# A change to a kernel

A Trainium2 kernel in Tile for eight cores. Each change is traced through the code before it is run; then its result is given, and at the end why.

## The inputs

From the reference program:

~~~python
kernel_name = 'mk_adj_ffn_d1_adj_r2_957d17'
_drawn_inputs = setup_float32
def setup_float32(seed: int=0):
    np.random.seed(seed)
    _w = jnp.asarray
    def _rec_inputs():
        import jax
        import jax.numpy as jnp
        _gk = jax.random.key(0)
        x = -0.0002928 + 1 * jax.random.normal(jax.random.fold_in(_gk, 1), (4096, 256), jnp.float32)
        _a = jax.random.bernoulli(jax.random.fold_in(_gk, 2), 0.000488281, (4096, 4096))
        _a = jnp.logical_or(_a, jnp.swapaxes(_a, -1, -2))
        _a = jnp.logical_or(_a, jnp.eye(4096, dtype=bool))
        _af = _a.astype(jnp.float32)
        _af = _af * jax.random.uniform(jax.random.fold_in(_gk, 3), (4096, 4096), jnp.float32, 0.05, 5.41998)
        adj = _af
        return (x, adj)
    x, adj = _rec_inputs()
    def _L0_gnn_setup():
        import jax, jax.numpy as jnp
        import numpy as np
        N = 4096
        D = 256
        EPS = 1e-12
        key = jax.random.key(0)
        k1, k2 = jax.random.split(key)
        cur = jax.random.normal(k1, (N, D), dtype=jnp.float32)
        incidence_m = jax.random.normal(k2, (N, N), dtype=jnp.float32)
        return {'cur': cur, 'incidence_m': incidence_m}
    _L0_gnn_all = _L0_gnn_setup()
    _L0_gnn_in = {k: v for k, v in _L0_gnn_all.items() if k in ()}
    del _L0_gnn_all
    def _L0_ffn_setup():
        import jax, jax.numpy as jnp
        import numpy as np
        D_MODEL = 256
        DFF = 1024
        E = 8
        K = 2
        B, N = (2, 1024)
        key = jax.random.key(0)
        ks = jax.random.split(key, 6)
        x = jax.random.normal(ks[0], (B, N, D_MODEL), dtype=jnp.float32)
        router_w = jax.random.normal(ks[1], (E, D_MODEL), dtype=jnp.float32) * 0.01
        lim1 = float(np.sqrt(6.0 / (D_MODEL + DFF)))
        w1_all = jax.random.uniform(ks[2], (E, DFF, D_MODEL), minval=-lim1, maxval=lim1, dtype=jnp.float32)
        w2_all = jax.random.uniform(ks[3], (E, D_MODEL, DFF), minval=-lim1, maxval=lim1, dtype=jnp.float32)
        b1_all = jax.random.normal(ks[4], (E, DFF), dtype=jnp.float32) * 0.01
        b2_all = jax.random.normal(ks[5], (E, D_MODEL), dtype=jnp.float32) * 0.01
        return {'x': x, 'router_w': router_w, 'w1_all': w1_all, 'b1_all': b1_all, 'w2_all': w2_all, 'b2_all': b2_all}
    _L0_ffn_all = _L0_ffn_setup()
    _L0_ffn_in = {k: v for k, v in _L0_ffn_all.items() if k in ('router_w', 'w1_all', 'b1_all', 'w2_all', 'b2_all')}
    del _L0_ffn_all
    return {'x': x, 'adj': adj, 'L0_ffn_router_w': _L0_ffn_in['router_w'], 'L0_ffn_w1_all': _L0_ffn_in['w1_all'], 'L0_ffn_b1_all': _L0_ffn_in['b1_all'], 'L0_ffn_w2_all': _L0_ffn_in['w2_all'], 'L0_ffn_b2_all': _L0_ffn_in['b2_all']}
def setup_float32(seed=0):
    import zlib
    import numpy as np
    out = dict(_drawn_inputs(seed))
    spreads = {}
    factors = {'L0_ffn_b1_all': 8.0, 'L0_ffn_b2_all': 8.0}
    for name, (base, spread) in spreads.items():
        noise = np.random.default_rng([zlib.crc32(name.encode()), seed]).standard_normal(out[name].shape)
        drawn = base * np.exp(spread * noise) if base else spread * noise
        out[name] = jnp.asarray(drawn.astype(out[name].dtype))
    for name, factor in factors.items():
        out[name] = (out[name] * factor).astype(out[name].dtype)
    return out
def setup_inputs():
    return {k: jnp.asarray(v).astype(jnp.bfloat16) for k, v in setup_float32(0).items()}
~~~

## The kernel

This version passes the check below.

~~~python
from concourse import mybir, bass
from concourse.libnrt import PhysicalAddress, logical_to_physical_core_id
from concourse.replica_groups import get_dma_mask_from_physical
from concourse.mybir import AluOpType as A, ActivationFunctionType as F, EngineType as ET
N_CORES = 8
GROUPS = [list(range(N_CORES))]
BF = mybir.dt.bfloat16
F32 = mybir.dt.float32
F16 = mybir.dt.float16
I32 = mybir.dt.int32
U32 = mybir.dt.uint32
AX = mybir.AxisListType.X
def input_shard_spec():
    c = ("core_a", "core_b", "hbm")
    return {
        "x": (c, None),
        "adj": (c, None),
        "L0_ffn_w1_all": (None, c, None),
        "L0_ffn_w2_all": (None, c, None),
    }
def kernel(tc, ins, outs):
    nc = tc.nc
    V, S, G, T = nc.vector, nc.scalar, nc.gpsimd, nc.tensor
    x, adj, rw = ins["x"], ins["adj"], ins["L0_ffn_router_w"]
    w1, b1, w2, b2 = (ins["L0_ffn_" + n] for n in ("w1_all", "b1_all", "w2_all", "b2_all"))
    out = outs[0]
    with tc.sbuf_pool(name="main", bufs=1) as P, \
            tc.manual_schedule(engines={ET.PE, ET.Activation, ET.DVE, ET.SP}):
        x_sb = P.tile([128, 2, 2, 256], BF, name="x_sb")
        xv = x[:, :].rearrange("(b p q) d -> b p (q d)", b=2, p=128, q=2)
        for b in range(2):
            nc.sync.dma_start(out=x_sb[:, b, :, :].rearrange("p q d -> p (q d)"), in_=xv[b])
        xt = x_sb[:].rearrange("p b q d -> p (b q) d")
        rwn = P.tile([8, 256], BF, name="rwn")
        nc.sync.dma_start(out=rwn[:], in_=rw[:, :])
        pid = nc.sync.partition_id()
        idf = P.tile([128, 128], F32, name="idf")
        idb = P.tile([128, 128], BF, name="idb")
        su = P.tile([128, 128], BF, name="su")
        ones = P.tile([128, 128], BF, name="ones")
        eps = P.tile([128, 1], F32, name="eps")
        V.memset(eps[:], 1e-5)
        dume = P.tile([128, 1], F32, name="dume")
        S.activation(dume[:], eps[:], F.Sqrt)
        V.memset(ones[:], 1.0)
        G.memset(idf[:], 1.0)
        G.affine_select(idf[:], idf[:], pattern=[[-1, 128]], base=0, channel_multiplier=1,
                        compare_op=A.is_equal, fill=0.0)
        iota_i = P.tile([128, 1024], I32, name="iota_i")
        iota_h = P.tile([128, 1024], F16, name="iota_h")
        iota8 = P.tile([128, 8], F32, name="iota8")
        sid_i = P.tile([128, 8], I32, name="sid_i")
        sid = P.tile([128, 8], F32, name="sid")
        W = 274
        cur_m = P.tile([128, 4, W], BF, name="cur_m")
        V.memset(cur_m[:, :, 256:W], 1.0)
        V.tensor_copy(idb[:], idf[:])
        st1 = P.tile([128, 4, 6], F32, name="st1")
        mv1 = P.tile([128, 4, 2], F32, name="mv1")
        r1 = P.tile([128, 4], F32, name="r1")
        sd1 = P.tile([128, 4], F32, name="sd1")
        xr = P.tile([128, 4, 8], F32, name="xr")
        with tc.psum_pool(name="pps", bufs=1) as PP:
            xT = P.tile([128, 4, 2, 128], BF, name="xT")
            for h in range(2):
                xp = PP.tile([128, 2, 2, 128], BF, name="xp", bufs=2)
                for t in range(2):
                    for k in range(2):
                        T.transpose(xp[:, t, k, :], xt[:, 2 * h + t, k * 128:(k + 1) * 128], idb[:])
                S.copy(xT[:, 2 * h:2 * h + 2, :, :], xp[:])
            rwT = P.tile([128, 2, 8], BF, name="rwT")
            rp = PP.tile([128, 2, 8], BF, name="rp")
            for k in range(2):
                T.transpose(rp[:, k, :], rwn[:, k * 128:(k + 1) * 128], idb[0:8, 0:8])
            S.copy(rwT[:], rp[:])
            xq = PP.tile([128, 5, 8], F32, name="xq")
            for k in range(2):
                T.matmul(xq[:, 4, :], lhsT=ones[:], rhs=rwT[:, k, :], start=k == 0, stop=k == 1)
            for t in range(4):
                for k in range(2):
                    T.matmul(xq[:, t, :], lhsT=xT[:, t, k, :], rhs=rwT[:, k, :], start=k == 0, stop=k == 1)
            nmr = P.tile([128, 4], F32, name="nmr")
            ms = P.tile([128, 4, 8], F32, name="ms")
            xrr = P.tile([128, 4, 8], F32, name="xrr")
            xqs = P.tile([128, 5, 8], F32, name="xqs")
            for t in range(4):
                V.bn_stats(st1[:, t, :], xt[:, t, :])
            for t in range(4):
                V.bn_aggr(mv1[:, t, :], st1[:, t, :])
            S.activation(sd1[:], mv1[:, :, 1], F.Sqrt, bias=eps[:])
            S.copy(xqs[:], xq[:])
            V.reciprocal(r1[:], sd1[:])
            V.scalar_tensor_tensor(nmr[:], mv1[:, :, 0], -1.0, r1[:], op0=A.mult, op1=A.mult)
            for t in (0, 1):
                S.activation(cur_m[:, t, 0:256], xt[:, t, :], F.Identity, scale=r1[:, t:t + 1], bias=nmr[:, t:t + 1])
            V.tensor_tensor(ms[:], mv1[:, :, 0:1].to_broadcast([128, 4, 8]),
                            xqs[:, 4, :].unsqueeze(1).to_broadcast([128, 4, 8]), op=A.mult)
            V.tensor_scalar(cur_m[:, 2, 0:256], xt[:, 2, :], mv1[:, 2, 0:1], r1[:, 2:3], op0=A.subtract, op1=A.mult)
            V.tensor_tensor(xr[:], xqs[:, 0:4, :], ms[:], op=A.subtract)
            V.tensor_scalar(cur_m[:, 3, 0:256], xt[:, 3, :], mv1[:, 3, 0:1], r1[:, 3:4], op0=A.subtract, op1=A.mult)
            V.tensor_tensor(xrr[:], xr[:], r1[:].unsqueeze(2).to_broadcast([128, 4, 8]), op=A.mult)
            V.tensor_copy(cur_m[:, :, 257:265], xrr[:])
            V.tensor_tensor(cur_m[:, :, 265:273], xrr[:], cur_m[:, :, 257:265], op=A.subtract)
        cur = P.tile([128, 8, 4, W], BF, name="cur")
        wmine = P.tile([128, 8, 512], BF, name="wmine")
        wall = [P.tile([128, 8, 512], BF, name="wall%d" % e) for e in range(8)]
        with tc.collective(replica_groups=GROUPS, shared_outs=[cur[:]], sems=1, stream="cur") as cc:
            inc = cc.remote_dma_broadcast_einops(
                cur[:].rearrange("p r t f -> p r (t f)"), cur_m[:].rearrange("p t f -> p (t f)"),
                remote_sem=cc.sems[0], repeat="R p f -> S p R f")
            cc.wait_inc(cc.sems[0], inc, acquire=[cur[:]])
        G.affine_select(su[:], ones[:], pattern=[[1, 128]], base=0, channel_multiplier=-1,
                        compare_op=A.is_gt, fill=0.0)
        G.iota(iota_i[:], pattern=[[1, 1024]], base=0, channel_multiplier=0)
        G.tensor_copy(iota_h[:], iota_i[:])
        G.tensor_copy(iota8[:], iota_i[:, 0:8])
        G.iota(sid_i[:], pattern=[[128, 8]], base=0, channel_multiplier=1)
        G.tensor_copy(sid[:], sid_i[:])
        xc = P.tile([128, 2, 1536], BF, name="xc")
        ytmp = [P.tile([128, 2, 512], BF, name="ytmp%d" % i) for i in range(2)]
        G.memset(xc[:, :, 1024:1536], 0.0)
        for i in range(2):
            G.memset(ytmp[i][:], 0.0)
        bT = P.tile([128, 80], F32, name="bT")
        x2 = P.tile([128, 4, 256], F32, name="x2")
        xln = P.tile([128, 4, 256], BF, name="xln")
        m12 = P.tile([128, 2, 4, 8], F32, name="m12")
        mr = P.tile([128, 2, 4, 8], BF, name="mr")
        tv = P.tile([128, 4, 8], F32, name="tv")
        ti = P.tile([128, 4, 8], U32, name="ti")
        tf = P.tile([128, 4, 2], F32, name="tf")
        rs2 = P.tile([128, 4], F32, name="rs2")
        gts = P.tile([128, 4, 8], BF, name="gts")
        s01 = P.tile([128, 2, 4], F32, name="s01")
        cch = P.tile([128, 3, 4], F32, name="cch")
        offs = P.tile([128, 8], F32, name="offs")
        offi = P.tile([1, 16], I32, name="offi")
        with tc.sbuf_pool(name="gnn", bufs=1) as Q, tc.psum_pool(name="gps", bufs=1) as PG:
            adj_sb = [None] * 4
            adj_v = adj[:, :].rearrange("(b p q) j -> b q p j", b=2, p=128, q=2)
            def load_adj(t, cs=(0, 1)):
                if adj_sb[t] is None:
                    adj_sb[t] = Q.tile([128, 4096], BF, name="adj", bufs=3)
                return [nc.sync.dma_start(out=adj_sb[t][:, c * 2048:(c + 1) * 2048],
                                          in_=adj_v[t // 2, t % 2, :, c * 2048:(c + 1) * 2048]) for c in cs]
            w1n = Q.tile([128, 8, 256], BF, name="w1n")
            w2n = Q.tile([128, 2, 1024], BF, name="w2n")
            bn = Q.tile([80, 128], BF, name="bn")
            mk = [Q.tile([128, 4096], BF, name="mk", bufs=2) for t in range(4)]
            inc = [Q.tile([128, 4096], BF, name="inc", bufs=2) for t in range(4)]
            cn = [Q.tile([128, 2], F32, name="cn%d" % t) for t in range(4)]
            sc = [Q.tile([128, 1], F32, name="sc%d" % t) for t in range(4)]
            incT = [None] * 4
            ag = [None] * 4
            x2T = [None] * 4
            CW = 1024
            def cnt(t, c):
                sl = slice(c * 2048, (c + 1) * 2048)
                r = V.tensor_scalar(mk[t][:, sl], adj_sb[t][:, sl], 0.0, 1e-24 if c == 0 else cn[t][:, 0:1],
                                    op0=A.is_gt, op1=A.add, accum_out=cn[t][:, c:c + 1])
                if c == 1:
                    S.activation(sc[t][:], cn[t][:, 1:2], F.Sqrt)
                return r
            def scale(t, c):
                sl = slice(c * CW, (c + 1) * CW)
                if c % 2 == 0:
                    V.tensor_scalar(inc[t][:, sl], adj_sb[t][:, sl], sc[t][:], None, op0=A.mult)
                else:
                    S.activation(inc[t][:, sl], adj_sb[t][:, sl], F.Copy, scale=sc[t][:])
            def add(t, c):
                sl = slice(c * CW, (c + 1) * CW)
                V.tensor_tensor(inc[t][:, sl], inc[t][:, sl], mk[t][:, sl], op=A.add)
            def tr(t, c):
                if c == 0:
                    incT[t] = Q.tile([128, 16, 128, 2], BF, name="incT", bufs=2)
                sl = slice(c * CW, (c + 1) * CW)
                pt = PG.tile([128, 512], F32, name="pt", bufs=3)
                incf = inc[t][:, sl].bitcast(F32)
                for k in range(4):
                    T.transpose(pt[:, k * 128:(k + 1) * 128], incf[:, k * 128:(k + 1) * 128], idf[:])
                return pt
            def ev(t, c, pt):
                S.copy(incT[t][:, c * 4:(c + 1) * 4, :, :].rearrange("p k i q -> p (k i q)").bitcast(F32), pt[:])
            def mm(t, c):
                if c == 0:
                    ag[t] = PG.tile([128, 512], F32, name="ag", bufs=2)
                for n in range(8 * c, 8 * c + 8):
                    k, q = n // 2, n % 2
                    T.matmul(ag[t][:, 0:273], lhsT=incT[t][:, k, :, q],
                             rhs=cur[:, k // 2, (k % 2) * 2 + q, 0:273], start=n == 0, stop=n == 31)
            lgs = [None] * 4
            st2 = [None] * 4
            def ra(t):
                rd = Q.tile([128, 1], F32, name="rd", bufs=2)
                lg = Q.tile([128, 8], F32, name="lg", bufs=2)
                V.reciprocal(rd[:], ag[t][:, 256:257])
                V.scalar_tensor_tensor(lg[:], ag[t][:, 257:265], rd[:], xr[:, t, :], op0=A.mult, op1=A.add)
                V.scalar_tensor_tensor(x2[:, t, :], ag[t][:, 0:256], rd[:], xt[:, t, :], op0=A.mult, op1=A.add)
                V.scalar_tensor_tensor(lg[:], ag[t][:, 265:273], rd[:], lg[:], op0=A.mult, op1=A.add)
                lgs[t] = lg
            def rb(t):
                st = Q.tile([128, 6], F32, name="st2", bufs=2)
                mv = Q.tile([128, 2], F32, name="mv2", bufs=2)
                sd = Q.tile([128, 1], F32, name="sd2", bufs=2)
                V.bn_stats(st[:], x2[:, t, :])
                V.max(tv[:, t, :], lgs[t][:])
                V.bn_aggr(mv[:], st[:])
                V.max_index(ti[:, t, :], tv[:, t, :], lgs[t][:])
                S.activation(sd[:], mv[:, 1:2], F.Sqrt, bias=eps[:])
                st2[t] = (mv, sd)
            def rc_(t):
                mv, sd = st2[t]
                V.reciprocal(rs2[:, t:t + 1], sd[:])
                V.tensor_scalar(xln[:, t, :], x2[:, t, :], mv[:, 0:1], rs2[:, t:t + 1], op0=A.subtract, op1=A.mult)
            def bias_t():
                bp = PG.tile([128, 80], BF, name="bp", tag="sm", bufs=3)
                T.transpose(bp[:], bn[:], idb[0:80, 0:80])
                S.copy(bT[:], bp[:])
            def wtr(i, eng):
                wp = PG.tile([128, 1024], BF, name="wp", tag="sm", bufs=3)
                if i < 4:
                    for e in range(2):
                        for k in range(2):
                            T.transpose(wp[:, (2 * e + k) * 128:(2 * e + k + 1) * 128],
                                        w1n[:, 2 * i + e, k * 128:(k + 1) * 128], idb[:])
                    eng(wmine[:, 2 * i:2 * i + 2, :].rearrange("p e (f k two) -> p e k two f", k=2, two=2)[:, :, :, 0, :],
                        wp[:, 0:512].rearrange("p (e k f) -> p e k f", e=2, k=2))
                else:
                    g = i - 4
                    for k in range(8):
                        T.transpose(wp[:, k * 128:(k + 1) * 128], w2n[:, g, k * 128:(k + 1) * 128], idb[:])
                    eng(wmine[:, 4 * g:4 * g + 4, :].rearrange("p e (d k two) -> p e k two d", k=8, two=2)[:, :, :, 1, :],
                        wp[:].rearrange("p (k e d) -> p e k d", k=8, e=4))
            load_adj(0)
            load_adj(1, (0,))
            cl = cnt(0, 0)
            cnt(0, 1)
            late = load_adj(1, (1,))
            load_adj(2)
            nc.sync.dma_start(out=w1n[:], in_=w1[:, :, :].rearrange("e f d -> f e d"))
            nc.sync.dma_start(out=w2n[:], in_=w2[:, :, :].rearrange("(g e) d f -> (e d) g f", g=2))
            load_adj(3)
            nc.sync.dma_start(out=bn[0:64, :], in_=b1[:, :].rearrange("e (r f) -> (e r) f", f=128))
            nc.sync.dma_start(out=bn[64:80, :], in_=b2[:, :].rearrange("e (k f) -> (e k) f", f=128))
            tc.add_manual_dep(late[0].ins, cl.ins.name,
                              mybir.DependencyInfo(mybir.DependencyClass.Sync, mybir.DependencyReason.DATA),
                              reason="let the broadcast of cur go first")
            def front(t, h0=None, h1=None, h2=None, h3=None):
                scale(t, 1)
                scale(t, 3)
                scale(t, 0)
                add(t, 0)
                ev(t, 0, tr(t, 0))
                if h0:
                    h0()
                scale(t, 2)
                if t < 3:
                    cnt(t + 1, 0)
                add(t, 1)
                ev(t, 1, tr(t, 1))
                if h1:
                    h1()
                add(t, 2)
                ev(t, 2, tr(t, 2))
                if h2:
                    h2()
                add(t, 3)
                if t < 3:
                    cnt(t + 1, 1)
                ev(t, 3, tr(t, 3))
                if h3:
                    h3()
            def seq(*fs):
                def f():
                    for g in fs:
                        g()
                return f
            def M(t, c):
                return lambda: mm(t, c)
            def wt():
                with tc.collective(replica_groups=GROUPS, shared_outs=[w[:] for w in wall], sems=8,
                                   stream="w") as cc:
                    for e in range(8):
                        inc_ = cc.remote_dma_broadcast_einops(wall[e][:], wmine[:, e, :], remote_sem=cc.sems[e],
                                                              repeat="R p f -> S p R f")
                    for e in range(8):
                        cc.wait_inc(cc.sems[e], inc_, acquire=[wall[e][:]])
            wu = PG.tile([128, 128], F32, name="wu", tag="ag", bufs=2)
            def warm(n):
                return lambda: [T.matmul(wu[:], lhsT=ones[:], rhs=ones[:], start=True, stop=True) for _ in range(n)]
            def W_(i):
                return lambda: wtr(i, S.copy)
            def R(t):
                return lambda: ra(t)
            def RB(t):
                return lambda: rb(t)
            def RC(t):
                return lambda: rc_(t)
            front(0, warm(6), warm(6), warm(6), warm(6))
            mm(0, 0)
            mm(0, 1)
            mm(0, 2)
            front(1, M(0, 3), M(1, 0), seq(R(0), M(1, 1)), seq(RB(0), M(1, 2)))
            front(2, seq(RC(0), M(1, 3)), M(2, 0), seq(R(1), M(2, 1)), seq(RB(1), M(2, 2)))
            front(3, seq(RC(1), M(2, 3), W_(0)), seq(M(3, 0), W_(1)), seq(R(2), M(3, 1), W_(2)),
                  seq(RB(2), M(3, 2), W_(3)))
            RC(2)()
            mm(3, 3)
            wtr(4, S.copy)
            wtr(5, S.copy)
            wt()
            bias_t()
            wu2 = PG.tile([128, 128], F32, name="wu2", tag="pt", bufs=3)
            def warm2(n):
                for _ in range(n):
                    T.matmul(wu2[:], lhsT=ones[:], rhs=ones[:], start=True, stop=True)
            warm2(20)
            ra(3)
            rb(3)
            dum2 = Q.tile([128, 1], F32, name="dum2")
            S.activation(dum2[:], eps[:], F.Exp)
            i8 = iota8[:].unsqueeze(1).to_broadcast([128, 4, 8])
            V.tensor_copy(tf[:], ti[:, :, 0:2])
            rgt = Q.tile([128, 2, 4, 8], F32, name="rgt")
            for j in range(2):
                V.tensor_tensor(m12[:, j, :, :], i8, tf[:, :, j:j + 1].to_broadcast([128, 4, 8]), op=A.is_equal)
                V.tensor_tensor(rgt[:, j, :, :], i8, tf[:, :, j:j + 1].to_broadcast([128, 4, 8]), op=A.is_gt)
            V.tensor_tensor(mr[:, 0, :, :], m12[:, 0, :, :], m12[:, 1, :, :], op=A.add)
            V.tensor_tensor(mr[:, 1, :, :], rgt[:, 0, :, :], rgt[:, 1, :, :], op=A.add)
            tot = PG.tile([128, 2, 8], F32, name="tot", tag="sm", bufs=3)
            for t in range(4):
                T.matmul(tot[:], lhsT=ones[:], rhs=mr[:, :, t, :], start=t == 0, stop=t == 3)
            so = PG.tile([128, 4, 8], F32, name="so", tag="sm", bufs=3)
            T.matmul(so[:], lhsT=su[:], rhs=mr[:, 0, :, :], start=True, stop=False)
            for t in range(3):
                T.matmul(so[:, t + 1:4, :], lhsT=ones[:],
                         rhs=mr[:, 0, t, :].unsqueeze(1).to_broadcast([128, 3 - t, 8]), start=False, stop=False)
            for t in range(4):
                T.matmul(so[:], lhsT=ones[:], rhs=mr[:, 1, t, :].unsqueeze(1).to_broadcast([128, 4, 8]),
                         start=False, stop=t == 3)
            warm2(26)
            V.tensor_scalar(offi[0:1, 0:8], tot[0:1, 0, :], 1.0, None, op0=A.max)
            V.tensor_copy(offi[0:1, 8:16], tot[0:1, 1, :])
            jk = Q.tile([128, 2, 4, 8], F32, name="jk")
            V.tensor_tensor(jk[:], m12[:], so[:].unsqueeze(1).to_broadcast([128, 2, 4, 8]), op=A.mult)
            V.reduce_sum(s01[:], jk[:], axis=AX)
            V.tensor_tensor(cch[:, 2, :], s01[:, 0, :], s01[:, 1, :], op=A.add)
            V.tensor_tensor(cch[:, 1, :], s01[:, 0, :], s01[:, 1, :], op=A.subtract)
            S.activation(cch[:, 0, :], cch[:, 2, :], F.Copy, scale=-0.5)
            S.activation(cch[:, 1, :], cch[:, 1, :], F.Abs, scale=0.5)
            rc_(3)
            V.tensor_copy(offs[:], tot[:, 1, :])
        with tc.sbuf_pool(name="ffn", bufs=1) as Q:
            yT = Q.tile([128, 2, 1536], BF, name="yT")
            Pc = [Q.tile([128, 1024], BF, name="Pc%d" % t) for t in range(4)]
            PT = [Q.tile([128, 512], BF, name="PT%d" % s) for s in range(8)]
            gsl = Q.tile([128, 8], F32, name="gsl")
            o = [Q.tile([128, 256], BF, name="o%d" % b) for b in range(4)]
            oall = [Q.tile([128, 7, 256], BF, name="oall%d" % b) for b in range(4)]
            with tc.psum_pool(name="fps", bufs=1) as PF:
                gx = {}
                for h in range(2):
                    hs = slice(h * 512, (h + 1) * 512)
                    for t in (1, 2, 3):
                        ab = Q.tile([128, 512], F16, name="ab", bufs=6)
                        S.activation(ab[:], iota_h[:, hs], F.Abs, bias=cch[:, 0, t:t + 1])
                        gx[h, t] = ab
                    pb = Q.tile([128, 512], BF, name="pb", bufs=2)
                    V.tensor_scalar(Pc[0][:, hs], iota_h[:, hs], s01[:, 0, 0:1], None, op0=A.is_equal)
                    V.tensor_scalar(pb[:], iota_h[:, hs], s01[:, 1, 0:1], None, op0=A.is_equal)
                    V.tensor_tensor(Pc[0][:, hs], Pc[0][:, hs], pb[:], op=A.add)
                    for t in (1, 2, 3):
                        V.tensor_scalar(Pc[t][:, hs], gx[h, t][:], cch[:, 1, t:t + 1], None, op0=A.is_equal)
                    g2 = [PF.tile([128, 512], F32, name="gx", tag="ph", bufs=4) for k in range(2)]
                    for t in range(4):
                        for k in range(2):
                            T.matmul(g2[k][:], lhsT=xln[:, t, k * 128:(k + 1) * 128], rhs=Pc[t][:, hs],
                                     start=t == 0, stop=t == 3)
                    gx[h] = g2
                for h in range(2):
                    hs = slice(h * 512, (h + 1) * 512)
                    S.copy(xc[:, 0, hs], gx[h][0][:])
                    V.tensor_copy(xc[:, 1, hs], gx[h][1][:])
                _, cnt_r = nc.values_load_multi_w_load_instructions(
                    offi[0:1, 0:8], engines=[ET.PE, ET.Activation, ET.DVE], min_val=0, max_val=512,
                    skip_runtime_bounds_check_because="counts are clamped to 1..512")
                _, off_r = nc.values_load_multi_w_load_instructions(
                    offi[0:1, 8:16], engines=[ET.DVE], min_val=0, max_val=1024,
                    skip_runtime_bounds_check_because="offsets are at most 1024")
                reg = {}
                for nm, eng in (("T", T), ("S", S), ("V", V)):
                    for e in range(8):
                        r = eng.shape_register(e)
                        eng.move_shape([r], [[(1, cnt_r[e])]])
                        reg[nm, e] = r
                def dyn(ap, nm, e):
                    return ap.shape_from_register(reg[nm, e])
                xes = {0: xc}
                def xcopy(e):
                    xe = Q.tile([128, 2, 512], BF, name="xe", bufs=3)
                    V.tensor_copy(xe[:], xc[:, :, bass.ds(off_r[e], 512)])
                    xes[e] = xe
                def expert_a(e):
                    hT = Q.tile([128, 8, 512], BF, name="hT", bufs=2)
                    xe = xes[e]
                    for r in range(8):
                        ph = PF.tile([128, 512], F32, name="ph", bufs=4)
                        for k in range(2):
                            T.matmul(dyn(ph[:], "T", e), lhsT=wall[e][:, r, :].rearrange("p (f k two) -> p k two f", k=2, two=2)[:, k, 0, :],
                                     rhs=dyn(xe[:, k, 0:512], "T", e), start=k == 0, stop=k == 1)
                        bias = bT[:, e * 8 + r:e * 8 + r + 1]
                        if r % 2 == 0 or r == 5:
                            S.activation(dyn(hT[:, r, :], "S", e), dyn(ph[:], "S", e), F.Relu, bias=bias)
                        else:
                            V.tensor_scalar(dyn(hT[:, r, :], "V", e), dyn(ph[:], "V", e), bias, 0.0,
                                            op0=A.add, op1=A.max)
                    return hT
                def expert_b(e, hT):
                    yt = ytmp[e % 2]
                    for k in range(2):
                        py = PF.tile([128, 512], F32, name="py%d" % k, tag="py%d" % k, bufs=1)
                        for r in range(8):
                            T.matmul(dyn(py[:], "T", e),
                                     lhsT=wall[e][:].rearrange("p r (d c two) -> p c two (r d)", c=8, two=2)[
                                         :, r, 1, k * 128:(k + 1) * 128],
                                     rhs=dyn(hT[:, r, :], "T", e), start=r == 0, stop=r == 7)
                        bias = bT[:, 64 + e * 2 + k:64 + e * 2 + k + 1]
                        if k == 0:
                            S.activation(dyn(yt[:, k, :], "S", e), dyn(py[:], "S", e), F.Identity, bias=bias)
                        else:
                            V.tensor_scalar(dyn(yt[:, k, :], "V", e), dyn(py[:], "V", e), bias, None, op0=A.add)
                def ycopy(e):
                    V.tensor_copy(yT[:, :, bass.ds(off_r[e], 512)], ytmp[e % 2][:])
                def gates():
                    d = Q.tile([128, 4, 8], F32, name="d")
                    V.tensor_tensor(d[:], tv[:], tv[:, :, 0:1].to_broadcast([128, 4, 8]), op=A.subtract)
                    V.tensor_tensor(d[:], d[:], rs2[:].unsqueeze(2).to_broadcast([128, 4, 8]), op=A.mult)
                    ex = Q.tile([128, 4, 8], F32, name="ex")
                    S.activation(ex[:], d[:], F.Exp)
                    z = Q.tile([128, 4], F32, name="z")
                    z2 = Q.tile([128, 4], F32, name="z2")
                    g = Q.tile([128, 4, 2], F32, name="g")
                    V.reduce_sum(z[:], ex[:], axis=AX)
                    V.reduce_sum(z2[:], ex[:, :, 0:2], axis=AX)
                    V.scalar_tensor_tensor(z[:], z[:], 1e-9, z2[:], op0=A.mult, op1=A.add)
                    V.reciprocal(z[:], z[:])
                    V.tensor_tensor(g[:], ex[:, :, 0:2], z[:].unsqueeze(2).to_broadcast([128, 4, 2]), op=A.mult)
                    gt = Q.tile([128, 2, 4, 8], F32, name="gt")
                    for j in range(2):
                        V.tensor_tensor(gt[:, j, :, :], m12[:, j, :, :], g[:, :, j:j + 1].to_broadcast([128, 4, 8]),
                                        op=A.mult)
                    V.tensor_tensor(gts[:], gt[:, 0, :, :], gt[:, 1, :, :], op=A.add)
                ge = Q.tile([128, 8, 8], F32, name="ge")
                em = Q.tile([128, 8, 8], F32, name="em")
                V.tensor_tensor(ge[:], sid[:].unsqueeze(2).to_broadcast([128, 8, 8]),
                                offs[:].unsqueeze(1).to_broadcast([128, 8, 8]), op=A.is_ge)
                G.tensor_copy(em[:], ge[:])
                G.tensor_tensor(em[:, :, 0:7], ge[:, :, 0:7], ge[:, :, 1:8], op=A.subtract)
                gs = PF.tile([128, 8, 8], F32, name="gs")
                def pts(s):
                    pp = PF.tile([128, 512], BF, name="ptp", bufs=1)
                    for t in range(4):
                        T.transpose(pp[:, t * 128:(t + 1) * 128], Pc[t][:, s * 128:(s + 1) * 128], idb[:])
                    S.copy(PT[s][:], pp[:])
                def gsm(s):
                    for t in range(4):
                        T.matmul(gs[:, s, :], lhsT=Pc[t][:, s * 128:(s + 1) * 128], rhs=gts[:, t, :],
                                 start=t == 0, stop=t == 3)
                hs_ = {0: expert_a(0)}
                xcopy(1)
                xcopy(2)
                pts(0)
                for e in range(1, 8):
                    hs_[e] = expert_a(e)
                    if e >= 2:
                        ycopy(e - 2)
                    if e + 2 < 8:
                        xcopy(e + 2)
                    pts(e)
                    if e == 2:
                        gates()
                    if e in (5, 6):
                        for q in range(4):
                            gsm(4 * (e - 5) + q)
                    expert_b(e - 1, hs_[e - 1])
                    if e == 7:
                        V.tensor_tensor(em[:], em[:], gs[:], op=A.mult)
                        V.reduce_sum(gsl[:], em[:], axis=AX)
                ycopy(6)
                expert_b(7, hs_[7])
                ycopy(7)
            with tc.psum_pool(name="cps", bufs=1) as PC:
                ysb = [Q.tile([128, 256], BF, name="ysb%d" % s) for s in range(8)]
                po = [PC.tile([128, 256], F32, name="po%d" % t) for t in range(4)]
                def ytr(s):
                    yp = PC.tile([128, 256], BF, name="yp", bufs=4)
                    for k in range(2):
                        T.transpose(yp[:, k * 128:(k + 1) * 128], yT[:, k, s * 128:(s + 1) * 128], idb[:])
                    if s % 2 == 0:
                        S.activation(ysb[s][:], yp[:], F.Copy, scale=gsl[:, s:s + 1])
                    else:
                        V.tensor_scalar(ysb[s][:], yp[:], gsl[:, s:s + 1], None, op0=A.mult)
                def sca(t, s):
                    T.matmul(po[t][:], lhsT=PT[s][:, t * 128:(t + 1) * 128], rhs=ysb[s][:], start=s == 0, stop=s == 7)
                for s in range(8):
                    ytr(s)
                    if s >= 2:
                        sca(0, s - 2)
                for s in (6, 7):
                    sca(0, s)
                for t in range(4):
                    if t >= 1:
                        for s in range(8):
                            sca(t, s)
                    V.tensor_tensor(o[t][:], po[t][:], x2[:, t, :], op=A.add)
                ov = out[:, :].rearrange("(r b p q) d -> b q p r d", r=8, b=2, p=128, q=2)
                with tc.collective(replica_groups=GROUPS, shared_outs=[q[:] for q in oall], sems=4,
                                   stream="o") as cc:
                    for b in range(4):
                        for arm in tc.SwitchCoreId([ET.Pool], n=256):
                            rank = arm.logical % N_CORES
                            dst = logical_to_physical_core_id(arm.logical - rank, arm.node_id_4, trn_type="TRN2")
                            total = 0
                            for r in range(1, N_CORES):
                                src = logical_to_physical_core_id(arm.logical - rank + r, arm.node_id_4,
                                                                  trn_type="TRN2")
                                mask = get_dma_mask_from_physical(src, dst)
                                total += bin(mask).count("1")
                                if r == rank:
                                    pa = PhysicalAddress.from_phys(dst, node_id=arm.node_id_4)
                                    cc.remote_dma(oall[b][:, r - 1, :], o[b][:], remote_sem=cc.sems[b],
                                                  pid=pa.pnc, routing_id=pa.rid, dma_engine_mask=mask)
                            if rank == 0:
                                if b == 0:
                                    cc.wait_entry_barrier(synchronizes=[q[:] for q in oall])
                                cc.wait_inc(cc.sems[b], total, acquire=[oall[b][:]])
                with tc.If(pid == 0):
                    for b in range(4):
                        nc.sync.dma_start(out=ov[b // 2, b % 2, :, 0, :], in_=o[b][:])
                        for lo, hi in ((1, 8),):
                            nc.sync.dma_start(out=ov[b // 2, b % 2, :, lo:hi, :], in_=oall[b][:, lo - 1:hi - 1, :])
~~~

## The check

Each version is built for the chip and then run in the instruction-level simulator with its race detector on. The run must end, and the outputs must be finite and agree with the reference within bounds. A version can fail by a data race, a semaphore race, a deadlock, NaN or inf, wrong values, a read of memory that it has not written, or a refusal by the build. The simulator fills memory that was never written with NaN and refuses most reads of bytes that still belong to an earlier tile. Tile gives a tile its slot at its first write; tiles of one tag take their slots in the order in which the code first writes them, while other ready work may be reordered; a deadlock over slots is found when the kernel is built.

## Change 1, to the kernel above

~~~diff
--- before.py
+++ after.py
@@ -302,12 +302,12 @@
             mm(0, 2)
             front(1, M(0, 3), M(1, 0), seq(R(0), M(1, 1)), seq(RB(0), M(1, 2)))
             front(2, seq(RC(0), M(1, 3)), M(2, 0), seq(R(1), M(2, 1)), seq(RB(1), M(2, 2)))
-            front(3, seq(RC(1), M(2, 3), W_(0)), seq(M(3, 0), W_(1)), seq(R(2), M(3, 1), W_(2)),
-                  seq(RB(2), M(3, 2), W_(3)))
+            front(3, seq(RC(1), M(2, 3), W_(0)), seq(M(3, 0), W_(4)), seq(R(2), M(3, 1), W_(1)),
+                  seq(RB(2), M(3, 2), W_(2)))
             RC(2)()
             mm(3, 3)
-            wtr(4, S.copy)
             wtr(5, S.copy)
+            wtr(3, S.copy)
             wt()
             bias_t()
             wu2 = PG.tile([128, 128], F32, name="wu2", tag="pt", bufs=3)
@@ -315,22 +315,27 @@
                 for _ in range(n):
                     T.matmul(wu2[:], lhsT=ones[:], rhs=ones[:], start=True, stop=True)
             warm2(20)
-            ra(3)
-            rb(3)
-            dum2 = Q.tile([128, 1], F32, name="dum2")
-            S.activation(dum2[:], eps[:], F.Exp)
+            rd3 = Q.tile([128, 1], F32, name="rd", bufs=2)
+            lg3 = Q.tile([128, 8], F32, name="lg", bufs=2)
+            st3 = Q.tile([128, 6], F32, name="st2", bufs=2)
+            mv3 = Q.tile([128, 2], F32, name="mv2", bufs=2)
+            sd3 = Q.tile([128, 1], F32, name="sd2", bufs=2)
+            V.reciprocal(rd3[:], ag[3][:, 256:257])
+            V.scalar_tensor_tensor(lg3[:], ag[3][:, 257:265], rd3[:], xr[:, 3, :], op0=A.mult, op1=A.add)
+            V.scalar_tensor_tensor(lg3[:], ag[3][:, 265:273], rd3[:], lg3[:], op0=A.mult, op1=A.add)
+            V.max(tv[:, 3, :], lg3[:])
+            V.max_index(ti[:, 3, :], tv[:, 3, :], lg3[:])
+            V.tensor_copy(tf[:], ti[:, :, 0:2])
             i8 = iota8[:].unsqueeze(1).to_broadcast([128, 4, 8])
-            V.tensor_copy(tf[:], ti[:, :, 0:2])
             rgt = Q.tile([128, 2, 4, 8], F32, name="rgt")
             for j in range(2):
                 V.tensor_tensor(m12[:, j, :, :], i8, tf[:, :, j:j + 1].to_broadcast([128, 4, 8]), op=A.is_equal)
+            for j in range(2):
                 V.tensor_tensor(rgt[:, j, :, :], i8, tf[:, :, j:j + 1].to_broadcast([128, 4, 8]), op=A.is_gt)
             V.tensor_tensor(mr[:, 0, :, :], m12[:, 0, :, :], m12[:, 1, :, :], op=A.add)
             V.tensor_tensor(mr[:, 1, :, :], rgt[:, 0, :, :], rgt[:, 1, :, :], op=A.add)
-            tot = PG.tile([128, 2, 8], F32, name="tot", tag="sm", bufs=3)
-            for t in range(4):
-                T.matmul(tot[:], lhsT=ones[:], rhs=mr[:, :, t, :], start=t == 0, stop=t == 3)
-            so = PG.tile([128, 4, 8], F32, name="so", tag="sm", bufs=3)
+            V.scalar_tensor_tensor(x2[:, 3, :], ag[3][:, 0:256], rd3[:], xt[:, 3, :], op0=A.mult, op1=A.add)
+            so = PG.tile([128, 4, 8], F32, name="so", tag="ag", bufs=2)
             T.matmul(so[:], lhsT=su[:], rhs=mr[:, 0, :, :], start=True, stop=False)
             for t in range(3):
                 T.matmul(so[:, t + 1:4, :], lhsT=ones[:],
@@ -338,17 +343,20 @@
             for t in range(4):
                 T.matmul(so[:], lhsT=ones[:], rhs=mr[:, 1, t, :].unsqueeze(1).to_broadcast([128, 4, 8]),
                          start=False, stop=t == 3)
+            tot = PG.tile([128, 2, 8], F32, name="tot", tag="pt", bufs=3)
+            for t in range(4):
+                T.matmul(tot[:], lhsT=ones[:], rhs=mr[:, :, t, :], start=t == 0, stop=t == 3)
             warm2(26)
-            V.tensor_scalar(offi[0:1, 0:8], tot[0:1, 0, :], 1.0, None, op0=A.max)
-            V.tensor_copy(offi[0:1, 8:16], tot[0:1, 1, :])
             jk = Q.tile([128, 2, 4, 8], F32, name="jk")
             V.tensor_tensor(jk[:], m12[:], so[:].unsqueeze(1).to_broadcast([128, 2, 4, 8]), op=A.mult)
             V.reduce_sum(s01[:], jk[:], axis=AX)
-            V.tensor_tensor(cch[:, 2, :], s01[:, 0, :], s01[:, 1, :], op=A.add)
-            V.tensor_tensor(cch[:, 1, :], s01[:, 0, :], s01[:, 1, :], op=A.subtract)
-            S.activation(cch[:, 0, :], cch[:, 2, :], F.Copy, scale=-0.5)
-            S.activation(cch[:, 1, :], cch[:, 1, :], F.Abs, scale=0.5)
-            rc_(3)
+            V.bn_stats(st3[:], x2[:, 3, :])
+            V.scalar_tensor_tensor(cch[:, 0, :], s01[:, 0, :], -1.0, s01[:, 1, :], op0=A.mult, op1=A.subtract)
+            V.tensor_tensor(cch[:, 2, :], s01[:, 0, :], s01[:, 1, :], op=A.subtract)
+            V.bn_aggr(mv3[:], st3[:])
+            S.activation(cch[:, 1, :], cch[:, 2, :], F.Abs)
+            V.tensor_scalar(offi[0:1, 0:8], tot[0:1, 0, :], 1.0, None, op0=A.max)
+            V.tensor_copy(offi[0:1, 8:16], tot[0:1, 1, :])
             V.tensor_copy(offs[:], tot[:, 1, :])
         with tc.sbuf_pool(name="ffn", bufs=1) as Q:
             yT = Q.tile([128, 2, 1536], BF, name="yT")
@@ -363,24 +371,26 @@
                     hs = slice(h * 512, (h + 1) * 512)
                     for t in (1, 2, 3):
                         ab = Q.tile([128, 512], F16, name="ab", bufs=6)
-                        S.activation(ab[:], iota_h[:, hs], F.Abs, bias=cch[:, 0, t:t + 1])
+                        S.activation(ab[:], iota_h[:, hs], F.Abs, bias=cch[:, 0, t:t + 1], scale=2.0)
                         gx[h, t] = ab
+                    if h == 0:
+                        S.activation(sd3[:], mv3[:, 1:2], F.Sqrt, bias=eps[:])
                     pb = Q.tile([128, 512], BF, name="pb", bufs=2)
                     V.tensor_scalar(Pc[0][:, hs], iota_h[:, hs], s01[:, 0, 0:1], None, op0=A.is_equal)
                     V.tensor_scalar(pb[:], iota_h[:, hs], s01[:, 1, 0:1], None, op0=A.is_equal)
                     V.tensor_tensor(Pc[0][:, hs], Pc[0][:, hs], pb[:], op=A.add)
                     for t in (1, 2, 3):
                         V.tensor_scalar(Pc[t][:, hs], gx[h, t][:], cch[:, 1, t:t + 1], None, op0=A.is_equal)
+                        if t == 2 and h == 0:
+                            V.reciprocal(rs2[:, 3:4], sd3[:])
+                            V.tensor_scalar(xln[:, 3, :], x2[:, 3, :], mv3[:, 0:1], rs2[:, 3:4],
+                                            op0=A.subtract, op1=A.mult)
                     g2 = [PF.tile([128, 512], F32, name="gx", tag="ph", bufs=4) for k in range(2)]
                     for t in range(4):
                         for k in range(2):
                             T.matmul(g2[k][:], lhsT=xln[:, t, k * 128:(k + 1) * 128], rhs=Pc[t][:, hs],
                                      start=t == 0, stop=t == 3)
                     gx[h] = g2
-                for h in range(2):
-                    hs = slice(h * 512, (h + 1) * 512)
-                    S.copy(xc[:, 0, hs], gx[h][0][:])
-                    V.tensor_copy(xc[:, 1, hs], gx[h][1][:])
                 _, cnt_r = nc.values_load_multi_w_load_instructions(
                     offi[0:1, 0:8], engines=[ET.PE, ET.Activation, ET.DVE], min_val=0, max_val=512,
                     skip_runtime_bounds_check_because="counts are clamped to 1..512")
@@ -393,6 +403,10 @@
                         r = eng.shape_register(e)
                         eng.move_shape([r], [[(1, cnt_r[e])]])
                         reg[nm, e] = r
+                for h in range(2):
+                    hs = slice(h * 512, (h + 1) * 512)
+                    S.copy(xc[:, 0, hs], gx[h][0][:])
+                    V.tensor_copy(xc[:, 1, hs], gx[h][1][:])
                 def dyn(ap, nm, e):
                     return ap.shape_from_register(reg[nm, e])
                 xes = {0: xc}
@@ -400,30 +414,41 @@
                     xe = Q.tile([128, 2, 512], BF, name="xe", bufs=3)
                     V.tensor_copy(xe[:], xc[:, :, bass.ds(off_r[e], 512)])
                     xes[e] = xe
-                def expert_a(e):
-                    hT = Q.tile([128, 8, 512], BF, name="hT", bufs=2)
-                    xe = xes[e]
+                hts = {}
+                def step(e, hook=None):
+                    if e < 8:
+                        hts[e] = Q.tile([128, 8, 512], BF, name="hT", bufs=2)
                     for r in range(8):
-                        ph = PF.tile([128, 512], F32, name="ph", bufs=4)
-                        for k in range(2):
-                            T.matmul(dyn(ph[:], "T", e), lhsT=wall[e][:, r, :].rearrange("p (f k two) -> p k two f", k=2, two=2)[:, k, 0, :],
-                                     rhs=dyn(xe[:, k, 0:512], "T", e), start=k == 0, stop=k == 1)
-                        bias = bT[:, e * 8 + r:e * 8 + r + 1]
-                        if r % 2 == 0 or r == 5:
-                            S.activation(dyn(hT[:, r, :], "S", e), dyn(ph[:], "S", e), F.Relu, bias=bias)
-                        else:
-                            V.tensor_scalar(dyn(hT[:, r, :], "V", e), dyn(ph[:], "V", e), bias, 0.0,
-                                            op0=A.add, op1=A.max)
-                    return hT
-                def expert_b(e, hT):
-                    yt = ytmp[e % 2]
-                    for k in range(2):
-                        py = PF.tile([128, 512], F32, name="py%d" % k, tag="py%d" % k, bufs=1)
-                        for r in range(8):
-                            T.matmul(dyn(py[:], "T", e),
-                                     lhsT=wall[e][:].rearrange("p r (d c two) -> p c two (r d)", c=8, two=2)[
-                                         :, r, 1, k * 128:(k + 1) * 128],
-                                     rhs=dyn(hT[:, r, :], "T", e), start=r == 0, stop=r == 7)
+                        if e < 8:
+                            ph = PF.tile([128, 512], F32, name="ph", bufs=4)
+                            for k in range(2):
+                                T.matmul(dyn(ph[:], "T", e),
+                                         lhsT=wall[e][:, r, :].rearrange("p (f k two) -> p k two f", k=2, two=2)[
+                                             :, k, 0, :],
+                                         rhs=dyn(xes[e][:, k, 0:512], "T", e), start=k == 0, stop=k == 1)
+                            bias = bT[:, e * 8 + r:e * 8 + r + 1]
+                            if r % 2 == 0:
+                                S.activation(dyn(hts[e][:, r, :], "S", e), dyn(ph[:], "S", e), F.Relu, bias=bias)
+                            else:
+                                V.tensor_scalar(dyn(hts[e][:, r, :], "V", e), dyn(ph[:], "V", e), bias, 0.0,
+                                                op0=A.add, op1=A.max)
+                        if e > 0:
+                            mm2(e - 1, r)
+                        if hook:
+                            hook(r)
+                pys = {}
+                def mm2(e, i):
+                    k = i // 4
+                    if i % 4 == 0:
+                        pys[k] = PF.tile([128, 512], F32, name="py%d" % k, tag="py%d" % k, bufs=1)
+                    py = pys[k]
+                    for r in (2 * (i % 4), 2 * (i % 4) + 1):
+                        T.matmul(dyn(py[:], "T", e),
+                                 lhsT=wall[e][:].rearrange("p r (d c two) -> p c two (r d)", c=8, two=2)[
+                                     :, r, 1, k * 128:(k + 1) * 128],
+                                 rhs=dyn(hts[e][:, r, :], "T", e), start=r == 0, stop=r == 7)
+                    if i % 4 == 3:
+                        yt = ytmp[e % 2]
                         bias = bT[:, 64 + e * 2 + k:64 + e * 2 + k + 1]
                         if k == 0:
                             S.activation(dyn(yt[:, k, :], "S", e), dyn(py[:], "S", e), F.Identity, bias=bias)
@@ -466,34 +491,30 @@
                     for t in range(4):
                         T.matmul(gs[:, s, :], lhsT=Pc[t][:, s * 128:(s + 1) * 128], rhs=gts[:, t, :],
                                  start=t == 0, stop=t == 3)
-                hs_ = {0: expert_a(0)}
+                def hook(e):
+                    def f(r):
+                        if r == 1 and e >= 2:
+                            ycopy(e - 2)
+                        if r == 3 and e + 1 < 8 and e > 0:
+                            xcopy(e + 1)
+                        if r == 5:
+                            pts(e)
+                            if e in (5, 6):
+                                for q in range(4):
+                                    gsm(4 * (e - 5) + q)
+                        if e == 3 and r == 6:
+                            gates()
+                    return f
                 xcopy(1)
-                xcopy(2)
-                pts(0)
-                for e in range(1, 8):
-                    hs_[e] = expert_a(e)
-                    if e >= 2:
-                        ycopy(e - 2)
-                    if e + 2 < 8:
-                        xcopy(e + 2)
-                    pts(e)
-                    if e == 2:
-                        gates()
-                    if e in (5, 6):
-                        for q in range(4):
-                            gsm(4 * (e - 5) + q)
-                    expert_b(e - 1, hs_[e - 1])
-                    if e == 7:
-                        V.tensor_tensor(em[:], em[:], gs[:], op=A.mult)
-                        V.reduce_sum(gsl[:], em[:], axis=AX)
+                for e in range(8):
+                    step(e, hook(e))
+                V.tensor_tensor(em[:], em[:], gs[:], op=A.mult)
+                V.reduce_sum(gsl[:], em[:], axis=AX)
                 ycopy(6)
-                expert_b(7, hs_[7])
-                ycopy(7)
-            with tc.psum_pool(name="cps", bufs=1) as PC:
                 ysb = [Q.tile([128, 256], BF, name="ysb%d" % s) for s in range(8)]
-                po = [PC.tile([128, 256], F32, name="po%d" % t) for t in range(4)]
-                def ytr(s):
-                    yp = PC.tile([128, 256], BF, name="yp", bufs=4)
+                po = [PF.tile([128, 256], F32, name="po%d" % t, tag="ph", bufs=4) for t in range(4)]
+                def ytr(s, tag):
+                    yp = PF.tile([128, 256], BF, name="yp", tag=tag, bufs=1)
                     for k in range(2):
                         T.transpose(yp[:, k * 128:(k + 1) * 128], yT[:, k, s * 128:(s + 1) * 128], idb[:])
                     if s % 2 == 0:
@@ -502,16 +523,20 @@
                         V.tensor_scalar(ysb[s][:], yp[:], gsl[:, s:s + 1], None, op0=A.mult)
                 def sca(t, s):
                     T.matmul(po[t][:], lhsT=PT[s][:, t * 128:(t + 1) * 128], rhs=ysb[s][:], start=s == 0, stop=s == 7)
-                for s in range(8):
-                    ytr(s)
-                    if s >= 2:
-                        sca(0, s - 2)
-                for s in (6, 7):
-                    sca(0, s)
+                step(8)
+                for s in range(4):
+                    ytr(s, ("ptp", "gs")[s % 2])
+                ycopy(7)
+                for s in range(3):
+                    for t in range(4):
+                        sca(t, s)
+                for s in range(4, 8):
+                    ytr(s, ("ptp", "gs", "py0", "py1")[s - 4])
                 for t in range(4):
-                    if t >= 1:
-                        for s in range(8):
-                            sca(t, s)
+                    sca(t, 3)
+                for t in range(4):
+                    for s in range(4, 8):
+                        sca(t, s)
                     V.tensor_tensor(o[t][:], po[t][:], x2[:, t, :], op=A.add)
                 ov = out[:, :].rearrange("(r b p q) d -> b q p r d", r=8, b=2, p=128, q=2)
                 with tc.collective(replica_groups=GROUPS, shared_outs=[q[:] for q in oall], sems=4,
~~~

### Trace

1. The diff, in order.
   - `wtr` order becomes 0, 4, 1, 2, 5, 3 (tag `sm`, `wmine`).
   - `ra(3)`, `rb(3)` and `rc_(3)` are inlined with `rd3, lg3, st3, mv3, sd3` from the `gnn` pool. The `dum2` Exp goes.
   - `so` moves to tag `ag` and `tot` to tag `pt`.
   - `cch` is doubled, and `ab` takes `scale=2.0`.
   - The Sqrt into `sd3` and the `rs2`/`xln` writes of t=3 move into the `ffn` scope.
   - The `xc` copies move behind the register loads.
   - `expert_a`/`expert_b` become `step`/`mm2` with hooks.
   - `po` and `yp` move from pool `cps` into `fps` tags `ph, ptp, gs, py0, py1`. `ycopy(7)` comes after four `ytr`.

2. Weights. The calls are `W_(0)`, `W_(4)`, `W_(1)`, `W_(2)`, `wtr(5)`, `wtr(3)`, so all six parts of `wmine` are written before `wt()` sends it. `W_(4)` reads `w2n`, whose DMA is issued before the first `front`. Each `wp` is drained by the `S.copy` that follows, so three `sm` slots suffice.

3. PSUM in `gps`. Tags `pt` 3, `ag` 2 and `sm` 3 make 8 banks, as before. First writes on `ag` run wu, ag0, ag1, ag2, ag3, so. With two slots, `so` needs ag2's slot, whose last reader is `ra(2)`, run in `front(3)`. ag3 may stay live while x2 is read. On `pt`, `wu2` holds one slot through `warm2(26)`; `tot` takes another, since every `pt` was evacuated by `ev`. No cycle here. Each of `so` and `tot` has its own bank, so `start=True` of `tot` cannot clear bits of `so`.

4. Router of t=3. Reciprocal, two logit sums, `V.max` and `max_index` run before `tf`. `x2[:, 3, :]` is written before `bn_stats(st3)`. `mv3` is written by `bn_aggr` before the Sqrt. Order and operands match the removed helpers. `rs2[:, 3:4]` is written at h=0, t=2, before `xln[:, 3, :]` and the matmuls that read it, and before `gates()`.

5. One-hot arithmetic. `cch[:, 0]` = s0·(−1) − s1, and `cch[:, 1]` = |s0 − s1|. `ab` = |2i − (s0+s1)|, which equals |s0−s1| exactly at i=s0 and i=s1. Slots are at most 1023, so the value is an integer of at most 2046. F16 holds every integer up to 2048, so the equality is exact.

6. Question: are `mv3` and `sd3` still valid in `ffn`? They are `Q.tile` of `gnn`, whose `with` has ended. `S.activation(sd3[:], mv3[:, 1:2], F.Sqrt, bias=eps[:])` comes after three `ab` writes on the same queue. If the new pool waited for every tile of the old one, `ab` would wait on a release that waits for an instruction behind `ab`: a deadlock. If waits follow bytes, only overlap counts.
   - In `gnn`, tiles laid out ahead of the small ones: adj 24 KiB, w1n 4, w2n 4, mk 16, inc 16, incT 16, about 80 KiB.
   - In `ffn`: yT 3, Pc 8, PT 8, o 2, oall 14, ab 6, pb 2, xe 6, hT 16, ysb 4, with under 3 KiB of small tiles; about 71 KiB.
   
   With both pools laid from one base in order of use, the `mv2` and `sd2` slots lie past the end of `ffn`. A tile's release depends on all its accessors, so a later access extends its life. The printed lines do not show how a closed pool is treated; this remains the open risk.

7. Registers and `xc`. `offi` is written from `tot` before the loads. The `xc` copies still precede `xcopy(1)` and `step(0)`. Offsets are at most 1024, so 1024+512=1536 fits. The four `gx` tiles hold all `ph` slots until those copies, and the first `ph` matmul waits for them; the copies wait only on earlier PE work and register loads.

8. `step`, first trips. Step 0: eight `ph` matmul pairs, evacuations alternating S and V; no `mm2`; `pts(0)` at r=5. `xes[1]` is already written. Step 1: `mm2(0, r)` beside each r; i=0..3 fill py0 with hT rows 0..7, i=4..7 py1. hT rows of expert 0 were evacuated in step 0. At r=3 `xcopy(2)`.
   Middle, step 4: hts[4] takes the slot of hts[2], whose last reader `mm2(2, 7)` was in step 3. `ycopy(2)` at r=1 reads ytmp[0], filled in step 3, and refilled only in step 5. `xcopy(5)` takes the slot of xe2, read last in step 2.
   Last: step 7 does `ycopy(5)` and `mm2(6, ·)`, then `ycopy(6)`; `step(8)` does `mm2(7, ·)` alone and allocates no hT. `pts(0..7)` all run. `gates()` at step 3 precedes `gsm` at steps 5 and 6. `gsm` covers s=0..7 before `em` reads `gs`.

9. PSUM in `fps`. `ph` 4, `ptp`, `gs`, `py0`, `py1` make 8 banks. `ytr(1)` into tag `gs` waits for the `em` multiply, issued earlier on DVE. `ytr(2)` waits for the S drain of `ytr(0)`; `ytr(3)` for the DVE drain of `ytr(1)`, ahead of `ycopy(7)`. `ytr(6)` and `ytr(7)` take py0 and py1 after `step(8)` drained them. The four `po` take the `ph` slots, all drained in step 7. Every wait points backwards on its queues.

10. Question: do `ytr(0..3)` before `ycopy(7)` read stale columns? They read columns 0..511. Expert 7 starts at 1024 − count7, and each of 512 tokens picks an expert once at most, so count7 ≤ 512 and the start is ≥ 512. Columns 0..511 therefore belong to experts 0..6, copied in ascending order by then. `ytr(4..7)` follow `ycopy(7)`.

11. Scatter. `sca(t, s)` runs s=0,1,2, then 3, then 4..7 for each t. Each `po[t]` has its own bank, start at s=0 and stop at s=7, so four open groups do not clear each other's bits; the Trainium skill puts that clearing at bank × quadrant. `ysb[0..3]` and `PT` are ready at each use.

12. Removed Exp dummy: only a table preload; no reader of `dum2` existed. The output collective reads `o[t]` as before.

13. Weighing. Numbers, slots and queues all close. The riskiest access is the Sqrt into `sd3` from `mv3` after `gnn` has ended; release after all accessors and the byte layout of step 6 close it, though not beyond doubt. Should it fail, a slot deadlock at the build is likeliest. The forecast is a pass, with moderate confidence.

Verdict before the run: it passes the check (chance of passing: 60 in 100).

### Result

The version deadlocked.

~~~text
concourse.bass_interp.DeadlockException: Deadlock detected!
Core 0, ins I-777, BassTilePoolBoundary (release boundary of pool gnn) from kernel.py::138 deadlocked waiting for instruction I-812, InstActivation from kernel.py::377 to complete in instruction I-777
Core 0, ins I-777, BassTilePoolBoundary (release boundary of pool gnn) from kernel.py::138 deadlocked waiting for instruction I-819, InstReciprocal from kernel.py::385 to complete in instruction I-777
Core 0, ins I-777, BassTilePoolBoundary (release boundary of pool gnn) from kernel.py::138 deadlocked waiting for instruction I-820, InstTensorScalarPtr from kernel.py::386 to complete in instruction I-777
Core 0, ins I-778, BassTilePoolBoundary (alloc boundary of pool ffn) from kernel.py::361 deadlocked waiting for instruction I-777, BassTilePoolBoundary (release boundary of pool gnn) from kernel.py::138 to complete in instruction I-778
Core 0, ins I-807, InstActivation from kernel.py::374 deadlocked waiting for instruction I-778, BassTilePoolBoundary (alloc boundary of pool ffn) from kernel.py::361 to complete in instruction I-807
Core 0, ins I-809, InstActivation from kernel.py::374 deadlocked waiting for instruction I-778, BassTilePoolBoundary (alloc boundary of pool ffn) from kernel.py::361 to complete in instruction I-809
Core 0, ins I-809, InstActivation from kernel.py::374 deadlocked waiting for instruction I-807, InstActivation from kernel.py::374 to start in instruction I-809
Core 0, ins I-811, InstActivation from kernel.py
~~~

## Trying a fix

Step 6 named this cycle: I-777, releasing gnn, waits for I-812 (Sqrt), I-819 and I-820, which use `sd3` or `mv3`; they stand behind I-807 and I-809, which wait through I-778. The two tiles belong in pool main. The message is cut at I-811.

~~~diff
--- before.py
+++ after.py
@@ -136,4 +136,6 @@
         offs = P.tile([128, 8], F32, name="offs")
         offi = P.tile([1, 16], I32, name="offi")
+        mv3 = P.tile([128, 2], F32, name="mv3")
+        sd3 = P.tile([128, 1], F32, name="sd3")
         with tc.sbuf_pool(name="gnn", bufs=1) as Q, tc.psum_pool(name="gps", bufs=1) as PG:
             adj_sb = [None] * 4
@@ -319,6 +321,4 @@
             lg3 = Q.tile([128, 8], F32, name="lg", bufs=2)
             st3 = Q.tile([128, 6], F32, name="st2", bufs=2)
-            mv3 = Q.tile([128, 2], F32, name="mv2", bufs=2)
-            sd3 = Q.tile([128, 1], F32, name="sd2", bufs=2)
             V.reciprocal(rd3[:], ag[3][:, 256:257])
             V.scalar_tensor_tensor(lg3[:], ag[3][:, 257:265], rd3[:], xr[:, 3, :], op0=A.mult, op1=A.add)
~~~

No access to a gnn tile is left after its scope: `rd3`, `lg3` and `st3` are used up inside it. Main grows by two padded slots, 64 bytes per partition, against about 203 KiB in use of about 208. The deadlock may have hidden a fault in the interleaved experts or in the PSUM slots that `yp` and `po` reuse, but their waits recount as backwards, so a pass is likely. Chance of passing: 86 in 100.

The patched version passed the check.

The pass confirms that moving the two tiles ends the deadlock, and that the rest of the change holds in the simulator; the patched version was not run on a chip. The patch cures the fault, adds no order and keeps the late Sqrt, for two more small slots in `main`. Finishing the Sqrt, `rs2` and `xln` before `gnn` closes would also mend it, but takes back that part of the change. The space total in the forecast is an estimate. Of the three late accessors only I-812 shares the Activation queue with I-807 and I-809; I-819 reads the `sd3` that I-812 writes, and I-820 the `rs2` that I-819 writes, so those two follow by their data.

## Why change 1 failed

The deciding rule comes from the message: the boundary that opens `ffn` waits for the boundary that closes `gnn`, and that one waits for every accessor of the pool's tiles, the late ones included. Before the change, `rb(3)` and `rc_(3)` made their last use of the statistics inside the `with` of `gnn`, so the release waited for nothing that stood behind work in `ffn`.

On a chip. The build stops while the instructions are being ordered, so no program exists and nothing reaches a chip.

The trace in hindsight. Step 6 found the right place, and even named the cycle, and left it as an open risk, but played it down with "With both pools laid from one base in order of use, the `mv2` and `sd2` slots lie past the end of `ffn`". That argument needs a layout that nothing printed gives, and a rule that only overlapping bytes make a new pool wait. The boundary waits on the whole pool, so no sum over single slots could close it.

Step 13 then used "release after all accessors" as protection, although this is the half of the rule that makes the release wait for the Sqrt.

Step 6 also miscounts `yT`: 2 × 1536 × 2 bytes is 6 KiB, not 3, so its total is about 3 KiB low. Step 4's "Order and operands match the removed helpers" is false of the order: `x2[:, 3, :]` and its statistics now come after the one-hot work, though every write still precedes its readers. The patched version passed, so the deadlock hid no second fault that the check finds.

To carry over. When a change moves a tile's last uses past the end of its pool's `with`, check whether they stand on an engine queue behind an instruction that needs the next pool, or depend on one: here the old pool's release waited for them and the new pool waited for that release. An assumed byte layout without overlap did not break the cycle.
